# Four-layer graph network on 64 graphs with an edge-gathered last layer

A Trainium2 kernel in raw Bass, and a series of changes to it. Each change is traced through the code, then its result is given.

The kernel runs one instruction stream per engine, and semaphores alone order the streams. A first phase of eight trips handles two groups of four graphs per trip, with doubled buffers such as `A[k]` and `t[k]`, and writes `hi`, `hj` and `res` to DRAM scratch. VectorE then turns zero counts into edge counts per row and edge offsets, and the largest count selects a fast branch or a general one. In the fast branch every graph has two chunks of 384 edges. TensorE gathers, applies the MLP and scatters, ScalarE evicts and takes square roots, VectorE weighs and normalises, and the sync engine loads and stores.

## The inputs

The reference program's inputs, by name, type and shape:

~~~text
x: float32 [64, 128, 128]
adj: float32 [64, 128, 128]
nodemask: bool [64, 128]
L0_gnn_W1: float32 [128, 128]
L0_gnn_b1: float32 [128]
L0_gnn_W2: float32 [128, 128]
L0_gnn_b2: float32 [128]
L0_gnn_eps: float32 [1]
L1_gnn_W: float32 [128, 256]
L1_gnn_b: float32 [128]
L2_gnn_weight: float32 [128, 128]
L2_gnn_bias: float32 [128]
L3_gnn_W1: float32 [256, 128]
L3_gnn_b1: float32 [128]
L3_gnn_W2: float32 [128, 128]
L3_gnn_b2: float32 [128]
L3_gnn_gamma: float32 [128]
L3_gnn_beta: float32 [128]
~~~

## The kernel

This version passes the check below. Parts that the changes do not touch are left out, as marked.

~~~python
import concourse.bass as bass
from concourse import mybir
from contextlib import ExitStack
P = 128
B = 64
GROUP = 4
GROUPS = B // GROUP
GW = GROUP * P
CH = 384
TILES = CH // P
FAST_CHUNKS = 2
CAPACITY = FAST_CHUNKS * CH
ALL_CHUNKS = -(-P * P // CH)
LN_EPS = 1e-5
MATS = ["L0_W1", "L0_W2", "L1_WaT", "L1_WbT", "L2_W", "L3_W1a", "L3_W1b", "L3_W2"]
ROWS = ["L0_b2", "L1_b", "L2_b", "L3_b1", "L3_b2", "gamma", "beta"]
COLS = ["L0_b1", "L0_eps"]
CONST_W = (len(MATS) + len(ROWS)) * P + len(COLS)
def gnn_stack(nc, x_d, a_d, at_d, mask_d, const_d, a_g, at_g, out_d):
    f32, bf16, f16 = mybir.dt.float32, mybir.dt.bfloat16, mybir.dt.float16
    i32, u8 = mybir.dt.int32, mybir.dt.uint8
    ALU = mybir.AluOpType
    ACT = mybir.ActivationFunctionType
    AX = mybir.AxisListType
    hi_s = nc.dram_tensor("hi_scratch", (B, P, P), f32).ap()
    hj_s = nc.dram_tensor("hj_scratch", (B, P, P), f32).ap()
    res_s = nc.dram_tensor("res_scratch", (B, P, P), f32).ap()
    ctx = ExitStack()
    with ctx:
        def sb(name, shape, dt=f32):
            return ctx.enter_context(nc.sbuf_tensor(name, shape, dt))
        def sem(name):
            return ctx.enter_context(nc.semaphore(name))
        const = sb("const", [P, CONST_W])
        C = {n: const[:, i * P:(i + 1) * P] for i, n in enumerate(MATS + ROWS)}
# ... lines 36 to 58 left out
        X = [sb(f"X{k}", [P, GROUP, P]) for k in K2]
        A = [sb(f"A{k}", [P, GROUP, P]) for k in K2]
        AT = [sb(f"AT{k}", [P, GROUP, P]) for k in K2]
# ... lines 62 to 64 left out
        R = [sb(f"R{k}", [P, GROUP, P]) for k in K2]
# ... lines 66 to 71 left out
        xb0 = [sb(f"xb0{k}", [P, GROUP, P]) for k in K2]
        sdis = [sb(f"sdis{k}", [P, GROUP, P]) for k in K2]
        bdeg = [sb(f"bdeg{k}", [P, GROUP, P]) for k in K2]
        res = [sb(f"res{k}", [P, GROUP, P]) for k in K2]
        hi = [sb(f"hi{k}", [P, GROUP, P]) for k in K2]
        hj = [sb(f"hj{k}", [P, GROUP, P]) for k in K2]
        isz = [sb(f"isz{k}", [P, GROUP, P]) for k in K2]
        stats = [sb(f"stats{k}", [P, GROUP, 6]) for k in K2]
        mv = [sb(f"mv{k}", [P, GROUP, 2]) for k in K2]
        std = [sb(f"std{k}", [P, GROUP]) for k in K2]
        rstd = [sb(f"rstd{k}", [P, GROUP]) for k in K2]
        deg = [sb(f"deg{k}", [P, GROUP]) for k in K2]
        rdeg = [sb(f"rdeg{k}", [P, GROUP]) for k in K2]
        rs0 = [sb(f"rs0{k}", [P, GROUP]) for k in K2]
        rsafe = [sb(f"rsafe{k}", [P, GROUP]) for k in K2]
        rsq = [sb(f"rsq{k}", [P, GROUP]) for k in K2]
        dis0 = [sb(f"dis0{k}", [P, GROUP]) for k in K2]
        dis = [sb(f"dis{k}", [P, GROUP]) for k in K2]
        maskg = [sb(f"maskg{k}", [P, GROUP]) for k in K2]
        zcount = sb("zcount", [P, B])
        cnt = sb("cnt", [P, B], bf16)
        cntf = sb("cntf", [P, B])
        end = sb("end", [P, B])
        off = sb("off", [P, B])
        most = sb("most", [1, 1])
        most_i = sb("most_i", [1, 1], i32)
# ... lines 98 to 107 left out
        S = [sb(f"S{q}", [P, CAPACITY]) for q in K2]
        T = [sb(f"T{c}", [P, CH]) for c in K2]
        hT = [sb(f"hT{c}", [P, CH]) for c in K2]
        ST = [sb(f"ST{c}", [P, TILES, P]) for c in K2]
        sq = sb("sq", [P, TILES, P])
        ysb = [sb(f"ysb{c}", [P, TILES, P]) for c in K2]
        WS = [sb(f"WS{c}", [P, TILES, P]) for c in K2]
# ... lines 115 to 128 left out
        bank = [ctx.enter_context(nc.psum_tensor(f"bank{n}", [P, 512], f32)) for n in range(8)]
        def psA(k, n):
            return bank[4 * k + n][:, :].rearrange("p (g f) -> p g f", g=GROUP)
        def flat(ap):
            return ap[:, :, :].rearrange("p g f -> p (g f)")
        V_ps = bank[0][:, 0:CH]
        H_ps = bank[1][:, 0:CH]
        ST_ps = bank[2][:, 0:CH].rearrange("p (t f) -> p t f", t=TILES)
        M_ps = [bank[3 + c][:, 0:CH].rearrange("p (t f) -> p t f", t=TILES) for c in K2]
        Y_ps = [bank[5 + c][:, 0:CH].rearrange("p (t f) -> p t f", t=TILES) for c in K2]
        O_ps = bank[7][:, 0:P]
        s_const = sem("const_loaded")
        s_mask = sem("mask_loaded")
        s_setp = sem("pool_setup_done")
        s_v = sem("vector_setup_steps")
        s_setv = sem("vector_setup_done")
        x_loaded = [sem(f"x_loaded{k}") for k in K2]
        a_loaded = [sem(f"a_loaded{k}") for k in K2]
        at_loaded = [sem(f"at_loaded{k}") for k in K2]
        names = ["a0_ready", "deg_done", "rs0_done", "rsafe_ready", "rsq_ready", "dis0_done", "dis_ready",
                 "hT_psum", "hT_ready", "u_psum", "rT_ready", "y_psum", "mask_ready",
                 "t0_done", "stats0", "var0", "std0", "rstd0", "x1_ready",
                 "x1T_psum", "x1T_ready", "pR_psum", "R_ready", "pb_done", "q_psum", "z_done",
                 "t1_done", "stats1", "var1", "std1", "rstd1", "x2_ready",
                 "x2T_psum", "x2T_ready", "s_psum", "s_ready", "o_psum", "xb0_done", "sdis_done", "xb_ready",
                 "t2_done", "stats2", "var2", "std2", "rstd2", "x3_ready",
                 "x3T_psum", "x3T_ready", "hh_psum", "hi_ready", "hj_ready",
                 "isz_done", "zeros_counted", "bdeg_done", "res_ready"]
        s = {n: sem(n) for n in names}
        stored = [sem(f"group_stored{k}") for k in K2]
        cnt_ready = sem("cnt_ready")
        count_psum = sem("count_psum")
        most_done = sem("most_done")
        end_ready = sem("end_ready")
# ... lines 163 to 173 left out
        SLOT_STORED = GROUPS // 2 * 3 * 16
        block = ctx.enter_context(nc.Block())
        @block.sync
        def _(sp):
            sp.dma_start(const[:, :], const_d).then_inc(s_const, 16)
            sp.dma_start(mask8[:, :], mask_d).then_inc(s_mask, 16)
            def load(dst, src, group, sm):
                sp.dma_start(flat(dst), src[bass.ds(group, 1), :, :].rearrange("o p c -> p (o c)")).then_inc(sm, 16)
            for k in K2:
                load(A[k], a_d, k, a_loaded[k])
                load(X[k], x_d, k, x_loaded[k])
                load(AT[k], at_d, k, at_loaded[k])
            def group_step(it, more):
                for k in K2:
                    n = 2 * it + k + 1
                    if more:
                        sp.wait_ge(s["t0_done"], n)
                        load(X[k], x_d, 2 * it + 2 + k, x_loaded[k])
                for k in K2:
                    n = 2 * it + k + 1
                    if more:
                        sp.wait_ge(s["z_done"], n)
                        sp.wait_ge(s["isz_done"], n)
                        load(A[k], a_d, 2 * it + 2 + k, a_loaded[k])
                for k in K2:
                    n = 2 * it + k + 1
                    if more:
                        sp.wait_ge(s["t2_done"], n)
                        load(AT[k], at_d, 2 * it + 2 + k, at_loaded[k])
                for k in K2:
                    n = 2 * it + k + 1
                    for buf, dst, ready in ((res, res_s, "res_ready"), (hi, hi_s, "hi_ready"), (hj, hj_s, "hj_ready")):
                        sp.wait_ge(s[ready], n)
                        sp.dma_start(dst[bass.ds(4 * (2 * it + k), GROUP), :, :].rearrange("g p f -> p g f"),
                                     buf[k][:, :, :]).then_inc(stored[k], 16)
            with sp.Fori(0, GROUPS // 2 - 1) as it:
                group_step(it, True)
            group_step(GROUPS // 2 - 1, False)
            for k in K2:
                sp.wait_ge(stored[k], SLOT_STORED)
            def load_a(g, q):
                sp.dma_start(gA[q][:, :], a_g[bass.ds(g, 1), :, :].rearrange("o p c -> p (o c)")).then_inc(ga_loaded[q], 16)
            def load_h(g, q):
                for dst, src in ((gHI, hi_s), (gHJ, hj_s), (gAT, at_g)):
                    sp.dma_start(dst[q][:, :], src[bass.ds(g, 1), :, :].rearrange("o p c -> p (o c)")).then_inc(gh_loaded[q], 16)
            def load_res(g, q):
                sp.dma_start(gRES[q][:, :], res_s[bass.ds(g, 1), :, :].rearrange("o p c -> p (o c)")).then_inc(gres_loaded[q], 16)
            def store(g, q, n):
                sp.wait_ge(b["out_ready"], n)
                sp.dma_start(out_d[bass.ds(g, 1), :, :].rearrange("o p c -> p (o c)"), y4[q][:, :]).then_inc(out_stored[q], 16)
            sp.wait_ge(most_ready, 1)
# ... lines 225 to 232 left out
            with sp.Else():
# ... lines 234 to 237 left out
                def pair_step(p, first, more):
                    for q in K2:
                        g = 2 * p + q
                        if more:
                            sp.wait_ge(b["pos_ready"], g + 1)
                            load_a(g + 2, q)
                    for q in K2:
                        g = 2 * p + q
                        if more:
                            sp.wait_ge(b["M_psum"], 2 * g + 2)
                            load_h(g + 2, q)
                        if not (first and q == 0):
                            if not (first and q == 1):
                                store(g - 2, q, g - 1)
                    for q in K2:
                        g = 2 * p + q
                        if more:
                            sp.wait_ge(b["t_done"], g + 1)
                            load_res(g + 2, q)
# ... lines 257 to 262 left out
                for q in K2:
                    sp.wait_ge(out_stored[q], 8 * B)
        @block.gpsimd
        def _(pool):
            nc.gpsimd.memset(zeros[:, :], 0.0)
            nc.gpsimd.memset(ident[:, :], 0.0)
            nc.gpsimd.memset(ones_b[:, :], 1.0)
            nc.gpsimd.memset(tri[:, :], 1.0)
            nc.gpsimd.memset(eps_col[:, :], LN_EPS)
            nc.gpsimd.memset(bias0[:, :, :], 0.0)
            nc.gpsimd.memset(bias3[:, :, :], 0.0)
            nc.gpsimd.iota(edge_i[:, :], pattern=[[1, CAPACITY]], base=0, channel_multiplier=0).then_inc(s_setp, 1)
            pool.wait_ge(s_setp, 1)
            nc.gpsimd.affine_select(out=ident[:, :], in_=ident[:, :], compare_op=ALU.not_equal, fill=1.0,
                                    base=0, pattern=[[-1, P]], channel_multiplier=1)
            nc.gpsimd.affine_select(out=tri[:, :], in_=tri[:, :], compare_op=ALU.is_ge, fill=0.0,
                                    base=0, pattern=[[1, P]], channel_multiplier=-1).then_inc(s_setp, 1)
            pool.wait_ge(s_setv, 1)
            beta = C["beta"]
            with pool.Fori(0, GROUPS // 2) as it:
                pool.wait_ge(s["res_ready"], 2 * it)
                for k in K2:
                    n = 2 * it + k + 1
                    nc.gpsimd.tensor_copy(maskg[k][:, :], mask[:, bass.ds(4 * (2 * it + k), GROUP)]).then_inc(s["mask_ready"], 1)
                for k in K2:
                    n = 2 * it + k + 1
                    pool.wait_ge(a_loaded[k], 16 * it + 16)
                    pool.wait_ge(s_setv, 1)
                    nc.gpsimd.tensor_scalar(isz[k][:, :, :], A[k][:, :, :], 0.0, None, ALU.is_equal).then_inc(s["isz_done"], 1)
                for k in K2:
                    n = 2 * it + k + 1
                    pool.wait_ge(s["deg_done"], n)
                    nc.gpsimd.tensor_tensor(bdeg[k][:, :, :], beta.unsqueeze(1).to_broadcast([P, GROUP, P]),
                                            deg[k][:, :].unsqueeze(2).to_broadcast([P, GROUP, P]), ALU.mult).then_inc(s["bdeg_done"], 1)
                for k in K2:
                    n = 2 * it + k + 1
                    pool.wait_ge(s["x2_ready"], n)
                    nc.gpsimd.tensor_tensor(xb0[k][:, :, :], xn[1][k][:, :, :],
                                            C["L2_b"].unsqueeze(1).to_broadcast([P, GROUP, P]), ALU.add).then_inc(s["xb0_done"], 1)
                for k in K2:
                    n = 2 * it + k + 1
                    pool.wait_ge(s["s_ready"], n)
                    nc.gpsimd.tensor_tensor(sdis[k][:, :, :], ssb[k][:, :, :],
                                            dis[k][:, :].unsqueeze(2).to_broadcast([P, GROUP, P]), ALU.mult).then_inc(s["sdis_done"], 1)
                    pool.wait_ge(s["sdis_done"], n)
                    pool.wait_ge(s["xb0_done"], n)
                    nc.gpsimd.tensor_tensor(xb[k][:, :, :], xb0[k][:, :, :], sdis[k][:, :, :], ALU.add).then_inc(s["xb_ready"], 1)
                for k in K2:
                    n = 2 * it + k + 1
                    pool.wait_ge(s["x3_ready"], n)
                    pool.wait_ge(s["bdeg_done"], n)
                    pool.wait_ge(stored[k], 48 * it)
                    nc.gpsimd.tensor_tensor(res[k][:, :, :], xn[2][k][:, :, :], bdeg[k][:, :, :], ALU.add).then_inc(s["res_ready"], 1)
        @block.scalar
        def _(act):
            act.wait_ge(s_const, 16)
            act.wait_ge(s_setp, 2)
            def ln_std(k, n, layer):
                act.wait_ge(s[f"var{layer}"], n)
                nc.scalar.activation(std[k][:, :], mv[k][:, :, 1], ACT.Sqrt, bias=eps_col[:, 0:1]).then_inc(s[f"std{layer}"], 1)
            def evict(k, n, ps, dst, wait, done, func=ACT.Copy, **kw):
                act.wait_ge(s[wait], n)
                nc.scalar.activation(dst[k][:, :, :], ps, func, **kw).then_inc(s[done], 1)
# ... lines 326 to 351 left out
            def relu(c, n):
                act.wait_ge(b["H_psum"], n)
                nc.scalar.activation(hT[c][:, :], H_ps, ACT.Relu).then_inc(b["hT_ready"], 1)
            def starts(c, n):
                act.wait_ge(b["M_psum"], n)
                nc.scalar.activation(ST[c][:, :, :], ST_ps, ACT.Copy).then_inc(b["ST_ready"], 1)
            def spread(n):
                act.wait_ge(b["ssum_ready"], n)
                nc.scalar.activation(esd[:, :], ssum[:, :], ACT.Sqrt, bias=eps_col[:, 0:1], scale=invp).then_inc(b["sd_ready"], 1)
            def square(c, n):
                act.wait_ge(b["Y_psum"], n)
                nc.scalar.activation(sq[:, :, :], Y_ps[c], ACT.Square).then_inc(b["sq_ready"], 1)
                nc.scalar.activation(ysb[c][:, :, :], Y_ps[c], ACT.Copy).then_inc(b["y_ready"], 1)
            def out_std(q, n):
                act.wait_ge(b["var_ready"], n)
                nc.scalar.activation(ostd[q][:, :], omv[q][:, 1:2], ACT.Sqrt, bias=eps_col[:, 0:1]).then_inc(b["ostd_ready"], 1)
# ... lines 368 to 379 left out
                def pair_step(p, first):
                    for q in K2:
                        g = 2 * p + q
                        for c in K2:
                            n = 2 * g + c + 1
                            relu(c, n)
                            starts(c, n)
                            if not (first and q == 0 and c == 0):
                                spread(n - 1)
                            square(c, n)
                            if c == 1 and not (first and q == 0):
                                out_std(1 - q, g)
# ... lines 392 to 397 left out
        def _(dve):
            step = [0]
            def then(ins):
                ins.then_inc(s_v, 1)
                step[0] += 1
                dve.wait_ge(s_v, step[0])
            dve.wait_ge(s_setp, 2)
            dve.wait_ge(s_const, 16)
            dve.wait_ge(s_mask, 16)
            nc.vector.tensor_copy(mask[:, :], mask8[:, :])
# ... lines 408 to 421 left out
                then(nc.vector.tensor_tensor(split[1][:, :], split[0][:, :], part[m + 1][:, :], ALU.subtract))
                then(nc.vector.tensor_copy(part[m + 2][:, :], split[1][:, :]))
                for r in range(3):
                    for c in range(copies):
                        last = nc.vector.tensor_copy(bias[32 * r:32 * r + 1, c, :], part[m + r][32 * r:32 * r + 1, :])
                then(last)
            nc.vector.memset(ssum[:, :], 0.0).then_inc(s_setv, 1)
            def ln_stats(k, n, layer):
                dve.wait_ge(s[f"t{layer}_done"], n)
                for g in range(GROUP):
                    last = nc.vector.bn_stats(stats[k][:, g, :], t[k][:, g, :])
                last.then_inc(s[f"stats{layer}"], 1)
            def ln_var(k, n, layer):
                dve.wait_ge(s[f"stats{layer}"], n)
                dve.wait_ge(s_const, 16)
                for g in range(GROUP):
                    last = nc.vector.bn_aggr(mv[k][:, g, :], stats[k][:, g, :])
                last.then_inc(s[f"var{layer}"], 1)
            def ln_rstd(k, n, layer):
                dve.wait_ge(s[f"std{layer}"], n)
                nc.vector.reciprocal(rstd[k][:, :], std[k][:, :]).then_inc(s[f"rstd{layer}"], 1)
            def ln_apply(k, n, layer):
                dve.wait_ge(s[f"rstd{layer}"], n)
                for g in range(GROUP):
                    last = nc.vector.tensor_scalar(xn[layer][k][:, g, :], t[k][:, g, :], mv[k][:, g, 0:1],
                                                   rstd[k][:, g:g + 1], ALU.subtract, ALU.mult)
                last.then_inc(s[f"x{layer + 1}_ready"], 1)
            def layer_norm(ns, layer):
                for stage in (ln_stats, ln_var, ln_rstd, ln_apply):
                    for k, n in enumerate(ns):
                        stage(k, n, layer)
            with dve.Fori(0, GROUPS // 2) as it:
                ns = [2 * it + 1, 2 * it + 2]
                for k, n in enumerate(ns):
                    dve.wait_ge(a_loaded[k], 16 * it + 16)
                    nc.vector.tensor_tensor(A0[k][:, :, :], A[k][:, :, :],
                                            scaled_id[:, :].unsqueeze(1).to_broadcast([P, GROUP, P]), ALU.add).then_inc(s["a0_ready"], 1)
                for k, n in enumerate(ns):
                    nc.vector.tensor_reduce(deg[k][:, :], A[k][:, :, :], AX.X, ALU.add).then_inc(s["deg_done"], 1)
                for k, n in enumerate(ns):
                    dve.wait_ge(s["deg_done"], n)
                    nc.vector.reciprocal(rdeg[k][:, :], deg[k][:, :])
                    nc.vector.tensor_scalar(rs0[k][:, :], deg[k][:, :], 1.0, 0.0, ALU.add, ALU.is_equal).then_inc(s["rs0_done"], 1)
                for k, n in enumerate(ns):
                    dve.wait_ge(s["rs0_done"], n)
                    nc.vector.scalar_tensor_tensor(rsafe[k][:, :], deg[k][:, :], 1.0, rs0[k][:, :], ALU.add, ALU.add).then_inc(s["rsafe_ready"], 1)
                for k, n in enumerate(ns):
                    dve.wait_ge(s["rsq_ready"], n)
                    nc.vector.reciprocal(dis0[k][:, :], rsq[k][:, :]).then_inc(s["dis0_done"], 1)
                for k, n in enumerate(ns):
                    dve.wait_ge(s["dis0_done"], n)
                    nc.vector.scalar_tensor_tensor(dis[k][:, :], rs0[k][:, :], 0.0, dis0[k][:, :], ALU.is_equal, ALU.mult).then_inc(s["dis_ready"], 1)
                for k, n in enumerate(ns):
                    dve.wait_ge(s["mask_ready"], n)
                    dve.wait_ge(x_loaded[k], 16 * it + 16)
                    dve.wait_ge(s["y_psum"], n)
                    for g in range(GROUP):
                        last = nc.vector.scalar_tensor_tensor(t[k][:, g, :], psA(k, 0)[:, g, :], maskg[k][:, g:g + 1],
                                                              X[k][:, g, :], ALU.mult, ALU.add)
                    last.then_inc(s["t0_done"], 1)
                layer_norm(ns, 0)
                for k, n in enumerate(ns):
                    dve.wait_ge(s["isz_done"], n)
                    nc.vector.tensor_reduce(zcount[:, bass.ds(4 * (2 * it + k), GROUP)], isz[k][:, :, :], AX.X, ALU.add).then_inc(s["zeros_counted"], 1)
                for k, n in enumerate(ns):
                    dve.wait_ge(s["pR_psum"], n)
                    nc.vector.tensor_tensor(pb[k][:, :, :], psA(k, 2), C["L1_b"].unsqueeze(1).to_broadcast([P, GROUP, P]), ALU.add).then_inc(s["pb_done"], 1)
                for k, n in enumerate(ns):
                    dve.wait_ge(s["q_psum"], n)
                    dve.wait_ge(s["pb_done"], n)
                    for g in range(GROUP):
                        last = nc.vector.scalar_tensor_tensor(z[k][:, g, :], psA(k, 0)[:, g, :], rdeg[k][:, g:g + 1],
                                                              pb[k][:, g, :], ALU.mult, ALU.add)
                    last.then_inc(s["z_done"], 1)
                for k, n in enumerate(ns):
                    dve.wait_ge(s["z_done"], n)
                    nc.vector.scalar_tensor_tensor(flat(t[k]), flat(z[k]), 0.0, flat(xn[0][k]), ALU.max, ALU.add).then_inc(s["t1_done"], 1)
                layer_norm(ns, 1)
                for k, n in enumerate(ns):
                    dve.wait_ge(s["s_psum"], n)
                    dve.wait_ge(s["dis_ready"], n)
                    nc.vector.tensor_tensor(ssb[k][:, :, :], psA(k, 2), dis[k][:, :].unsqueeze(2).to_broadcast([P, GROUP, P]), ALU.mult).then_inc(s["s_ready"], 1)
                for k, n in enumerate(ns):
                    dve.wait_ge(s["o_psum"], n)
                    dve.wait_ge(s["xb_ready"], n)
                    for g in range(GROUP):
                        last = nc.vector.scalar_tensor_tensor(t[k][:, g, :], psA(k, 0)[:, g, :], dis[k][:, g:g + 1],
                                                              xb[k][:, g, :], ALU.mult, ALU.add)
                    last.then_inc(s["t2_done"], 1)
                layer_norm(ns, 2)
                for k, n in enumerate(ns):
                    dve.wait_ge(s["hh_psum"], n)
                    dve.wait_ge(stored[k], 48 * it)
                    nc.vector.tensor_tensor(hi[k][:, :, :], psA(k, 2), C["L3_b1"].unsqueeze(1).to_broadcast([P, GROUP, P]), ALU.add).then_inc(s["hi_ready"], 1)
            dve.wait_ge(s["zeros_counted"], GROUPS)
            nc.vector.tensor_scalar(cntf[:, :], zcount[:, :], -1.0, float(P), ALU.mult, ALU.add)
            nc.vector.tensor_scalar(cnt[:, :], zcount[:, :], -1.0, float(P), ALU.mult, ALU.add).then_inc(cnt_ready, 1)
            dve.wait_ge(count_psum, 1)
            nc.vector.tensor_copy(end[:, :], bank[0][:, 0:B]).then_inc(end_ready, 1)
            nc.vector.tensor_reduce(most[0:1, :], bank[1][0:1, 0:B], AX.X, ALU.max).then_inc(most_done, 1)
            dve.wait_ge(end_ready, 1)
            nc.vector.tensor_tensor(off[:, :], end[:, :], cntf[:, :], ALU.subtract).then_inc(end_ready, 1)
            dve.wait_ge(most_done, 1)
            nc.vector.tensor_copy(most_i[0:1, :], most[0:1, :]).then_inc(most_ready, 1)
            def prep_rank(q, g):
                nc.vector.tensor_scalar(nz[q][:, :], gA[q][:, :], 0.0, None, ALU.not_equal).then_inc(b["nz_done"], 1)
                dve.wait_ge(b["nz_done"], g + 1)
                nc.vector.tensor_tensor_scan(rank[q][:, :], nz[q][:, :], zeros[:, :], 0.0, ALU.add, ALU.add).then_inc(b["rank_done"], 1)
                dve.wait_ge(b["rank_done"], g + 1)
            def prep(q, g, load):
                dve.wait_ge(ga_loaded[q], load)
                nc.vector.tensor_scalar(below[:, :], edge[:, :], end[:, bass.ds(g, 1)], None, ALU.is_lt).then_inc(b["below_done"], 1)
                prep_rank(q, g)
                nc.vector.scalar_tensor_tensor(pos[q][:, :], rank[q][:, :], off[:, bass.ds(g, 1)], nz[q][:, :],
                                               ALU.add, ALU.mult).then_inc(b["pos_ready"], 1)
                dve.wait_ge(b["below_done"], g + 1)
                nc.vector.scalar_tensor_tensor(S[q][:, :], edge[:, :], off[:, bass.ds(g, 1)], below[:, :],
                                               ALU.is_ge, ALU.mult).then_inc(b["S_ready"], 1)
            def ends(c, e0, n):
                dve.wait_ge(b["V_psum"], n)
                nc.vector.tensor_tensor(T[c][:, :], V_ps, edge1[:, e0:e0 + CH], ALU.is_equal).then_inc(b["T_ready"], 1)
            def weigh(c, n):
                dve.wait_ge(b["sq_ready"], n)
                nc.vector.tensor_reduce(ssum[:, :], sq[:, :, :], AX.X, ALU.add).then_inc(b["ssum_ready"], 1)
                dve.wait_ge(b["sd_ready"], n)
                nc.vector.reciprocal(erstd[:, :], esd[:, :]).then_inc(b["rstd_done"], 1)
                dve.wait_ge(b["rstd_done"], n)
                dve.wait_ge(b["ST_ready"], n)
                for i in range(TILES):
                    last = nc.vector.scalar_tensor_tensor(WS[c][:, i, :], M_ps[c][:, i, :], erstd[:, i:i + 1],
                                                          ST[c][:, i, :], ALU.mult, ALU.mult)
                last.then_inc(b["WS_ready"], 1)
            def scale_sum(q, src):
                nc.vector.tensor_tensor(gout[q][:, :], src, C["gamma"], ALU.mult).then_inc(b["gamma_done"], 1)
            def norm_stats(q, g, load):
                dve.wait_ge(b["gamma_done"], g + 1)
                dve.wait_ge(gres_loaded[q], load)
                nc.vector.tensor_tensor(tout[q][:, :], gout[q][:, :], gRES[q][:, :], ALU.add).then_inc(b["t_done"], 1)
                dve.wait_ge(b["t_done"], g + 1)
                nc.vector.bn_stats(ostats[q][:, :], tout[q][:, :]).then_inc(b["stats_done"], 1)
                dve.wait_ge(b["stats_done"], g + 1)
                dve.wait_ge(s_const, 16)
                nc.vector.bn_aggr(omv[q][:, :], ostats[q][:, :]).then_inc(b["var_ready"], 1)
            def norm_apply(q, g, stores):
                dve.wait_ge(b["ostd_ready"], g + 1)
                nc.vector.reciprocal(orstd[q][:, :], ostd[q][:, :]).then_inc(b["orstd_done"], 1)
                dve.wait_ge(b["orstd_done"], g + 1)
                dve.wait_ge(out_stored[q], stores)
                nc.vector.tensor_scalar(y4[q][:, :], tout[q][:, :], omv[q][:, 0:1], orstd[q][:, 0:1],
                                        ALU.subtract, ALU.mult).then_inc(b["out_ready"], 1)
            dve.wait_ge(most_ready, 1)
            dve.wait_ge(end_ready, 2)
            fullest = dve.value_load(most_i[0:1, 0:1], min_val=0, max_val=P * P)
            with dve.If(fullest > CAPACITY):
                with dve.Fori(0, B) as g:
# ... lines 577 to 581 left out
                    nc.vector.scalar_tensor_tensor(pos32[:, :], rank[0][:, :], goff[:, 0:1], nz[0][:, :],
                                                   ALU.add, ALU.mult).then_inc(b["shifted"], 1)
                    with dve.Fori(0, ALL_CHUNKS) as c:
                        n = g * ALL_CHUNKS + c + 1
                        dve.wait_ge(b["shifted"], n + g)
                        nc.vector.tensor_copy(pos[0][:, :], pos32[:, :]).then_inc(b["pos_ready"], 1)
                        nc.vector.tensor_scalar(below[:, 0:CH], edge[:, 0:CH], gend[:, 0:1], None, ALU.is_lt).then_inc(b["below_done"], 1)
                        dve.wait_ge(b["below_done"], n)
                        nc.vector.scalar_tensor_tensor(S[0][:, 0:CH], edge[:, 0:CH], goff[:, 0:1], below[:, 0:CH],
                                                       ALU.is_ge, ALU.mult).then_inc(b["S_ready"], 1)
                        ends(0, 0, n)
                        weigh(0, n)
                        dve.wait_ge(b["S_ready"], n)
                        nc.vector.tensor_scalar(pos32[:, :], pos32[:, :], float(CH), None, ALU.subtract)
                        nc.vector.tensor_scalar(goff[:, :], goff[:, :], float(CH), None, ALU.subtract)
                        nc.vector.tensor_scalar(gend[:, :], gend[:, :], float(CH), None, ALU.subtract).then_inc(b["shifted"], 1)
                        dve.wait_ge(b["O_psum"], n)
                        nc.vector.tensor_tensor(acc[:, :], acc[:, :], O_ps, ALU.add).then_inc(b["acc_done"], 1)
                        dve.wait_ge(b["acc_done"], n)
                    scale_sum(0, acc[:, :])
                    norm_stats(0, g, 16 * g + 16)
                    norm_apply(0, g, 16 * g)
            with dve.Else():
                def pair_step(p, first, more):
                    for q in K2:
                        g = 2 * p + q
                        for c in K2:
                            n = 2 * g + c + 1
                            ends(c, c * CH, n)
                            if c == 1 and not (first and q == 0):
                                dve.wait_ge(b["O_psum"], g)
                                scale_sum(1 - q, O_ps)
                            if not (first and q == 0 and c == 0):
                                weigh(1 - c, n - 1)
                            if c == 0:
                                if q == 0:
                                    prep(1, g + 1, 16 * p + 16)
                                elif more:
                                    prep(0, g + 1, 16 * p + 32)
                                if not first:
                                    norm_apply(q, g - 2, 16 * (p - 1))
                            elif not (first and q == 0):
                                norm_stats(1 - q, g - 1, 16 * (p + q))
                prep(0, 0, 16)
                pair_step(0, True, True)
                with dve.Fori(1, B // 2 - 1) as p:
                    pair_step(p, False, True)
                pair_step(B // 2 - 1, False, False)
                weigh(1, 2 * B)
                norm_apply(0, B - 2, 8 * B - 16)
                dve.wait_ge(b["O_psum"], B)
                scale_sum(1, O_ps)
                norm_stats(1, B - 1, 8 * B)
                norm_apply(1, B - 1, 8 * B - 16)
        @block.tensor
        def _(pe):
            pe.wait_ge(s_setv, 1)
            pe.wait_ge(s_setp, 2)
            def products(k, bk, lhs, rhs, done, bias=None):
                if bias is not None:
                    nc.tensor.matmul(flat(psA(k, bk)), ones_b[:, :], flat(bias), start=True, stop=False)
                for g in range(GROUP):
                    last = nc.tensor.matmul(psA(k, bk)[:, g, :], lhs(g), rhs(g), start=bias is None,
                                            stop=bias is None or g == GROUP - 1)
                if done:
                    last.then_inc(s[done], 1)
            def transposes(k, src, done):
                for g in range(GROUP):
                    last = nc.tensor.transpose(psA(k, 1)[:, g, :], src[k][:, g, :], ident[:, :])
                last.then_inc(s[done], 1)
            with pe.Fori(0, GROUPS // 2) as it:
                ns = [2 * it + 1, 2 * it + 2]
# ... lines 654 to 694 left out
            def place(q, c, n_s):
                pe.wait_ge(b["S_ready"], n_s)
                nc.tensor.matmul(V_ps, pos[q][:, :], S_half(q, c), start=True, stop=True).then_inc(b["V_psum"], 1)
            def S_half(q, c):
                return S[q][:, c * CH:(c + 1) * CH].bitcast(bf16).rearrange("p (e h) -> p e h", h=2)[:, :, 1]
            def gather(q, c, slot, n, load):
                pe.wait_ge(b["T_ready"], n)
                pe.wait_ge(gh_loaded[q], load)
                nc.tensor.matmul(H_ps, gHI[q][:, :], S[q][:, c * CH:(c + 1) * CH], start=True, stop=False)
                nc.tensor.matmul(H_ps, gHJ[q][:, :], T[slot][:, :], start=False, stop=True).then_inc(b["H_psum"], 1)
            def rows(q, c, slot, n, first):
                if not first:
                    pe.wait_ge(b["ST_ready"], n - 1)
                for i in range(TILES):
                    nc.tensor.transpose(ST_ps[:, i, :], S[q][:, c * CH + i * P:c * CH + (i + 1) * P], ident[:, :])
                for i in range(TILES):
                    last = nc.tensor.matmul(M_ps[slot][:, i, :], T[slot][:, i * P:(i + 1) * P], gAT[q][:, :], start=True, stop=True)
                last.then_inc(b["M_psum"], 1)
            def mlp(slot, n):
                pe.wait_ge(b["hT_ready"], n)
                nc.tensor.matmul(Y_ps[slot].rearrange("p t f -> p (t f)"), ones_b[:, :], flat(bias3), start=True, stop=False)
                for i in range(TILES):
                    last = nc.tensor.matmul(Y_ps[slot][:, i, :], hT[slot][:, i * P:(i + 1) * P], w2c[:, :], start=False, stop=i == TILES - 1)
                last.then_inc(b["Y_psum"], 1)
            def scatter(q, slot, n, start, stop):
                pe.wait_ge(b["WS_ready"], n)
                pe.wait_ge(b["y_ready"], n)
                for i in range(TILES):
                    last = nc.tensor.matmul(O_ps, WS[slot][:, i, :], ysb[slot][:, i, :],
                                            start=start and i == 0, stop=stop and i == TILES - 1)
                if stop:
                    last.then_inc(b["O_psum"], 1)
            pe.wait_ge(most_ready, 1)
            fullest = pe.value_load(most_i[0:1, 0:1], min_val=0, max_val=P * P)
            with pe.If(fullest > CAPACITY):
# ... lines 730 to 737 left out
            with pe.Else():
                def pair_step(p, first, last):
                    for q in K2:
                        g = 2 * p + q
                        for c in K2:
                            n = 2 * g + c + 1
                            gather(q, c, c, n, 48 * p + 48)
                            rows(q, c, c, n, first and q == 0 and c == 0)
                            if c == 0:
                                place(q, 1, g + 1)
                            elif not (last and q == 1):
                                place(1 - q, 0, g + 2)
                            mlp(c, n)
                            if not (first and q == 0 and c == 0):
                                scatter(q if c else 1 - q, 1 - c, n - 1, c == 1, c == 0)
# ... lines 753 to 758 left out
def kernel(x, adj, nodemask, L0_gnn_W1, L0_gnn_b1, L0_gnn_W2, L0_gnn_b2, L0_gnn_eps, L1_gnn_W, L1_gnn_b,
# ... lines 760 to 764 left out
    def grouped(a):
        return np.ascontiguousarray(a.reshape(GROUPS, GROUP, P, P).transpose(0, 2, 1, 3).reshape(GROUPS, P, GW))
# ... lines 767 to 780 left out
    ap = {n: nc.dram_tensor(n, a.shape, mybir.dt.from_np(a.dtype), kind="ExternalInput").ap() for n, a in arrays.items()}
    out = nc.dram_tensor("out", (B, P, P), mybir.dt.float32, kind="ExternalOutput").ap()
# ... lines 783 to 787 left out
~~~

## The check

Each version is built for the chip and then run in the instruction-level simulator with its race detector on. The run must end, and the outputs must be finite and agree with the reference within bounds. A version can fail by a data race (a PSUM bank conflict among them), a semaphore race, a deadlock, NaN or inf, wrong values, a read of memory that it has not written, or a refusal by the build. The simulator fills memory that was never written with NaN and refuses most reads of bytes that still belong to an earlier tile.

## Change 1, to the kernel above

~~~diff
--- before.py
+++ after.py
@@ -136,7 +136,7 @@
         ST_ps = bank[2][:, 0:CH].rearrange("p (t f) -> p t f", t=TILES)
         M_ps = [bank[3 + c][:, 0:CH].rearrange("p (t f) -> p t f", t=TILES) for c in K2]
         Y_ps = [bank[5 + c][:, 0:CH].rearrange("p (t f) -> p t f", t=TILES) for c in K2]
-        O_ps = bank[7][:, 0:P]
+        O_ps = [bank[7][:, 128 * q:128 * q + P] for q in K2]
         s_const = sem("const_loaded")
         s_mask = sem("mask_loaded")
         s_setp = sem("pool_setup_done")
@@ -551,9 +551,8 @@
                     last = nc.vector.scalar_tensor_tensor(WS[c][:, i, :], M_ps[c][:, i, :], erstd[:, i:i + 1],
                                                           ST[c][:, i, :], ALU.mult, ALU.mult)
                 last.then_inc(b["WS_ready"], 1)
-            def scale_sum(q, src):
+            def norm_stats(q, src, g, load):
                 nc.vector.tensor_tensor(gout[q][:, :], src, C["gamma"], ALU.mult).then_inc(b["gamma_done"], 1)
-            def norm_stats(q, g, load):
                 dve.wait_ge(b["gamma_done"], g + 1)
                 dve.wait_ge(gres_loaded[q], load)
                 nc.vector.tensor_tensor(tout[q][:, :], gout[q][:, :], gRES[q][:, :], ALU.add).then_inc(b["t_done"], 1)
@@ -596,10 +595,9 @@
                         nc.vector.tensor_scalar(goff[:, :], goff[:, :], float(CH), None, ALU.subtract)
                         nc.vector.tensor_scalar(gend[:, :], gend[:, :], float(CH), None, ALU.subtract).then_inc(b["shifted"], 1)
                         dve.wait_ge(b["O_psum"], n)
-                        nc.vector.tensor_tensor(acc[:, :], acc[:, :], O_ps, ALU.add).then_inc(b["acc_done"], 1)
+                        nc.vector.tensor_tensor(acc[:, :], acc[:, :], O_ps[0], ALU.add).then_inc(b["acc_done"], 1)
                         dve.wait_ge(b["acc_done"], n)
-                    scale_sum(0, acc[:, :])
-                    norm_stats(0, g, 16 * g + 16)
+                    norm_stats(0, acc[:, :], g, 16 * g + 16)
                     norm_apply(0, g, 16 * g)
             with dve.Else():
                 def pair_step(p, first, more):
@@ -608,9 +606,6 @@
                         for c in K2:
                             n = 2 * g + c + 1
                             ends(c, c * CH, n)
-                            if c == 1 and not (first and q == 0):
-                                dve.wait_ge(b["O_psum"], g)
-                                scale_sum(1 - q, O_ps)
                             if not (first and q == 0 and c == 0):
                                 weigh(1 - c, n - 1)
                             if c == 0:
@@ -621,7 +616,8 @@
                                 if not first:
                                     norm_apply(q, g - 2, 16 * (p - 1))
                             elif not (first and q == 0):
-                                norm_stats(1 - q, g - 1, 16 * (p + q))
+                                dve.wait_ge(b["O_psum"], g)
+                                norm_stats(1 - q, O_ps[1 - q], g - 1, 16 * (p + q))
                 prep(0, 0, 16)
                 pair_step(0, True, True)
                 with dve.Fori(1, B // 2 - 1) as p:
@@ -630,8 +626,7 @@
                 weigh(1, 2 * B)
                 norm_apply(0, B - 2, 8 * B - 16)
                 dve.wait_ge(b["O_psum"], B)
-                scale_sum(1, O_ps)
-                norm_stats(1, B - 1, 8 * B)
+                norm_stats(1, O_ps[1], B - 1, 8 * B)
                 norm_apply(1, B - 1, 8 * B - 16)
         @block.tensor
         def _(pe):
@@ -720,7 +715,7 @@
                 pe.wait_ge(b["WS_ready"], n)
                 pe.wait_ge(b["y_ready"], n)
                 for i in range(TILES):
-                    last = nc.tensor.matmul(O_ps, WS[slot][:, i, :], ysb[slot][:, i, :],
+                    last = nc.tensor.matmul(O_ps[q], WS[slot][:, i, :], ysb[slot][:, i, :],
                                             start=start and i == 0, stop=stop and i == TILES - 1)
                 if stop:
                     last.then_inc(b["O_psum"], 1)
~~~

This change splits `O_ps` into two column slices of `bank[7]`, one per graph parity, and folds `scale_sum` into `norm_stats`, so that its read of `O_ps` now comes after `weigh`. Two things are to be checked: whether `scatter` never writes one slice of `bank[7]` while `norm_stats` reads the other, and whether `norm_stats` has read `O_ps[q]` before the `scatter` of two graphs later overwrites it.

In the first pair step TensorE finishes graph 0 with `scatter(0, 1, 2, False, True)`, which raises `O_psum` to 1. At `q` = 1, `c` = 1 it issues `scatter(1, 0, 3, True, False)`, a write of `O_ps[1]`, columns 128 to 255 of `bank[7]`. Its own waits are `WS_ready` >= 3 and `y_ready` >= 3. VectorE raises `WS_ready` to 3 inside `weigh(0, 3)`. The read of `O_ps[0]`, the `gamma` product in `norm_stats`, now stands after that call, behind an `O_psum` >= 1 that the earlier scatter supplies. No line before this scatter makes TensorE wait for this read, so the third `WS_ready` releases write and read together. Both slices lie in one 2 KiB bank on all 128 partitions. The Trainium skill's page "PSUM — Partial Sum Buffer" says two engines there collide even on disjoint columns.

For reuse of one slice, `O_ps[0]` is next written by `scatter(0, 0, 5, True, False)`, which needs `WS_ready` >= 5. VectorE issues `weigh(0, 5)` only after waiting for `gamma_done` >= 1, so that read is over. The slices are safe; the shared bank is not.

Verdict: it fails with a data race.

Result: the version failed with a data race.

~~~text
PsumBankConflict: PSUM bank conflict (core 0): PE WRITE(bank7) and the earlier DVE READ(bank7) both use PSUM bank 7, partitions 0-31, and nothing orders them: the earlier instruction is DVE instruction #1092 and engine PE is only synchronized with DVE instructions through #1091. Two engines may not access one 2048-byte PSUM bank within the same 32-partition quadrant at the same time, reads included and whether or not their bytes overlap (here partitions 0-127 on DVE and 0-127 on PE): the bank is one single-ported RAM per partition and the hardware does not arbitrate. On trn2 the NEFF runs to completion and NRT reports TRAINIUM_NC_ERROR_TYPE_PSUM_COLLISION (NRT_EXEC_COMPLETED_WITH_ERR, code 1004), a colliding read can return corrupted data and a colliding Activation or DVE write is mostly dropped; measured for every pairing of a PE write, an Activation read or write and a DVE read or write in one block, clean across quadrants and across banks. Order the two with a semaphore wait, or put them on different banks. (neuron-cc's scheduler fences such pairs, in a pass concourse does not run; Tile serializes the accesses to each PSUM bank.)
[cut]
~~~

## Change 2, to the kernel above

~~~diff
--- before.py
+++ after.py
@@ -302,8 +302,9 @@
                 for k in K2:
                     n = 2 * it + k + 1
                     pool.wait_ge(s["s_ready"], n)
-                    nc.gpsimd.tensor_tensor(sdis[k][:, :, :], ssb[k][:, :, :],
-                                            dis[k][:, :].unsqueeze(2).to_broadcast([P, GROUP, P]), ALU.mult).then_inc(s["sdis_done"], 1)
+                    for g in range(GROUP):
+                        last = nc.gpsimd.tensor_scalar(sdis[k][:, g, :], ssb[k][:, g, :], dis[k][:, g:g + 1], None, ALU.mult)
+                    last.then_inc(s["sdis_done"], 1)
                     pool.wait_ge(s["sdis_done"], n)
                     pool.wait_ge(s["xb0_done"], n)
                     nc.gpsimd.tensor_tensor(xb[k][:, :, :], xb0[k][:, :, :], sdis[k][:, :, :], ALU.add).then_inc(s["xb_ready"], 1)
@@ -433,7 +434,6 @@
                 last.then_inc(s[f"stats{layer}"], 1)
             def ln_var(k, n, layer):
                 dve.wait_ge(s[f"stats{layer}"], n)
-                dve.wait_ge(s_const, 16)
                 for g in range(GROUP):
                     last = nc.vector.bn_aggr(mv[k][:, g, :], stats[k][:, g, :])
                 last.then_inc(s[f"var{layer}"], 1)
~~~

This change computes `sdis` with four per-slice `tensor_scalar` instructions instead of one broadcast `tensor_tensor`, and drops the `s_const` wait from `ln_var`. Two things are to be checked: whether `sdis_done`, raised by the last slice alone, covers all four slices before `xb` is computed, and whether the remaining wait in `ln_var` orders `bn_aggr` after everything it reads.

Each of the four `tensor_scalar` instructions writes one slice `sdis[k][:, g, :]` along the free dimension, on all 128 partitions. The Trainium skill's "GPSIMD Engine Reference" gives each core the same 16 partitions of every instruction, and says an instruction completes when all eight cores have landed their writes. Each core takes its instructions in FIFO order, so completion of slice 3 puts slices 0 to 2 behind it. `sdis_done` still rises once per `k` per trip, and `pool.wait_ge(s["sdis_done"], n)` stands before `xb[k]`. The inputs are ready: `s_ready` comes from a VectorE instruction that itself waited for `dis_ready` >= n. VectorE rewrites `dis[k]` only in the next trip, after waiting for `xb_ready`, hence after all four reads.

`bn_aggr` reads only `stats[k]`. The four `bn_stats` run in VectorE's strict FIFO queue, the last raises the counter, and `dve.wait_ge(s[f"stats{layer}"], n)` remains. The dropped wait on `s_const` guarded no operand here. VectorE had also passed `dve.wait_ge(s_const, 16)` in setup, and nothing lowers that counter. The remaining wait is enough.

Verdict: it passes the check.

Result: the version passed the check.

## Change 3, to the kernel above

~~~diff
--- before.py
+++ after.py
@@ -287,13 +287,13 @@
                 for k in K2:
                     n = 2 * it + k + 1
                     pool.wait_ge(a_loaded[k], 16 * it + 16)
-                    pool.wait_ge(s_setv, 1)
                     nc.gpsimd.tensor_scalar(isz[k][:, :, :], A[k][:, :, :], 0.0, None, ALU.is_equal).then_inc(s["isz_done"], 1)
                 for k in K2:
                     n = 2 * it + k + 1
                     pool.wait_ge(s["deg_done"], n)
-                    nc.gpsimd.tensor_tensor(bdeg[k][:, :, :], beta.unsqueeze(1).to_broadcast([P, GROUP, P]),
-                                            deg[k][:, :].unsqueeze(2).to_broadcast([P, GROUP, P]), ALU.mult).then_inc(s["bdeg_done"], 1)
+                    for g in range(GROUP):
+                        last = nc.gpsimd.tensor_scalar(bdeg[k][:, g, :], beta, deg[k][:, g:g + 1], None, ALU.mult)
+                    last.then_inc(s["bdeg_done"], 1)
                 for k in K2:
                     n = 2 * it + k + 1
                     pool.wait_ge(s["x2_ready"], n)
~~~

This change removes the `s_setv` wait inside the GpSimd loop and computes `bdeg` with four per-slice `tensor_scalar` instructions that take `deg` as a per-partition scalar. Two things are to be checked: whether the `s_setv` wait before the loop orders every read of `beta` after the load of `const`, and whether `bdeg_done`, raised by the last slice alone, covers all of `bdeg[k]` before `res[k]` is computed.

`beta` is a slice of `const`, which one DMA loads while adding 16 to `s_const`. VectorE waits for `s_const` >= 16 at the start of its setup, and the last setup instruction, `nc.vector.memset(ssum[:, :], 0.0).then_inc(s_setv, 1)`, comes after that wait. GpSimd passes `pool.wait_ge(s_setv, 1)` before `with pool.Fori(0, GROUPS // 2) as it:`. Nothing lowers the counter, so the wait inside the loop was already met on every trip. The `isz` test reads only `A[k]`, behind its own `a_loaded[k]` wait. Every read of `beta` follows the load.

The four products write disjoint slices of `bdeg[k]`, and each Q7 core handles its own 16 partitions in FIFO order. Completion of the fourth on all eight cores therefore covers the first three. `bdeg_done` rises once per `k` per trip, matching `pool.wait_ge(s["bdeg_done"], n)` before `res[k]`. `deg[k]` is ready by `deg_done` >= n. VectorE overwrites it only in the next trip, after waiting for `xb_ready`, which GpSimd raises later in its queue than these reads. `bdeg[k]` is reused only after `res_ready` >= 2 * it, so both uses are ordered.

Verdict: it passes the check.

Result: the version passed the check.
